# Moving the evacuation of the transposed spectral input from ScalarE to VectorE in the attention batches

A Trainium2 kernel in raw Bass, reviewed for correctness before it was run.

## The reference

~~~python
import numpy as np
import jax
import jax.numpy as jnp
def _softmax(x, axis=-1):
    return jax.nn.softmax(x, axis=axis)
def _gelu(x):
    return jax.nn.gelu(x, approximate=True)
def _silu(x):
    return jax.nn.silu(x)
def _sigmoid(x):
    return jax.nn.sigmoid(x)
def _layernorm(x, axis=-1, eps=1e-05):
    m = jnp.mean(x, axis=axis, keepdims=True)
    v = jnp.var(x, axis=axis, keepdims=True)
    return (x - m) / jnp.sqrt(v + eps)
def _scatter_add(tgt, idx, src, axis=0):
    return tgt.at[idx].add(src)
def _segment_sum(src, seg, n):
    return jax.ops.segment_sum(src, seg, n)
kernel_name = 'mk_macaron_d2_jaxref_r8_f95d7f'
def setup_inputs(seed: int=0):
    np.random.seed(seed)
    _w = jnp.asarray
    def _L0_attn_setup():
        import jax, jax.numpy as jnp
        import numpy as np
        B, T, D, H, R = (4, 512, 128, 16, 32)
        DH = D // H
        key = jax.random.key(seed)
        ks = jax.random.split(key, 5)
        s = 0.02
        return {'x': jax.random.normal(ks[0], (B, T, D), dtype=jnp.float32), 'Wq': jax.random.normal(ks[1], (D, D), dtype=jnp.float32) * s, 'bq': jnp.zeros((D,), dtype=jnp.float32), 'Wd': jax.random.normal(ks[2], (D, R), dtype=jnp.float32) * s, 'bd': jnp.zeros((R,), dtype=jnp.float32), 'Wu': jax.random.normal(ks[3], (R, 2 * D), dtype=jnp.float32) * s, 'bu': jnp.zeros((2 * D,), dtype=jnp.float32), 'Wo': jax.random.normal(ks[4], (D, D), dtype=jnp.float32) * s, 'bo': jnp.zeros((D,), dtype=jnp.float32)}
    _L0_attn_in = _L0_attn_setup()
    def _L0_ffn_setup():
        import jax, jax.numpy as jnp
        import numpy as np
        D_MODEL = 128
        key = jax.random.key(seed)
        k_x, k_w, k_a1, k_a2 = jax.random.split(key, 4)
        x = jax.random.normal(k_x, (4, 256, D_MODEL), dtype=jnp.float32)
        weight = jax.random.normal(k_w, (D_MODEL, D_MODEL), dtype=jnp.float32) * 0.02
        aux_weight1 = jax.random.normal(k_a1, (D_MODEL, D_MODEL), dtype=jnp.float32) * 0.02
        aux_weight2 = jax.random.normal(k_a2, (D_MODEL, D_MODEL), dtype=jnp.float32) * 0.02
        bias = jnp.zeros((D_MODEL,), dtype=jnp.float32)
        return {'x': x, 'weight': weight, 'aux_weight1': aux_weight1, 'aux_weight2': aux_weight2, 'bias': bias}
    _L0_ffn_in = _L0_ffn_setup()
    def _L1_attn_setup():
        import math
        import jax, jax.numpy as jnp
        import numpy as np
        B, C, D = (4, 256, 128)
        DQ = DV = 64
        H = 16
        key = jax.random.key(seed)
        kx, kq, kk, kv, kw = jax.random.split(key, 5)
        x = jax.random.normal(kx, (B, C, D), dtype=jnp.float32)
        Q = jax.random.normal(kq, (DQ, D, H), dtype=jnp.float32) / math.sqrt(D)
        K = jax.random.normal(kk, (DQ, D, H), dtype=jnp.float32) / math.sqrt(D)
        V = jax.random.normal(kv, (DV, D, H), dtype=jnp.float32) / math.sqrt(D)
        W = jax.random.normal(kw, (D, DV, H), dtype=jnp.float32) / math.sqrt(DV)
        return {'x': x, 'Q': Q, 'K': K, 'V': V, 'W': W}
    _L1_attn_in = _L1_attn_setup()
    def _L1_ffn_setup():
        import jax, jax.numpy as jnp
        import numpy as np
        B, N, D = (4, 256, 128)
        SPARSITY = 0.01
        key = jax.random.key(seed)
        k1, k2, k3 = jax.random.split(key, 3)
        x = jax.random.normal(k1, (B, N, D), dtype=jnp.float32)
        spatial = jax.random.normal(k2, (D, D), dtype=jnp.float32) * 0.02
        freq = jnp.fft.fft(spatial, axis=-1)
        k = int(D * SPARSITY)
        mag = jnp.abs(freq)
        kth = jax.lax.top_k(mag, k)[0][:, -1:]
        w_sparse = jnp.where(mag >= kth, freq, 0.0 + 0j)
        bias = jax.random.normal(k3, (D,), dtype=jnp.float32) * 0.01
        return {'x': x, 'w_freq_real': jnp.real(w_sparse).astype(jnp.float32), 'w_freq_imag': jnp.imag(w_sparse).astype(jnp.float32), 'bias': bias}
    _L1_ffn_in = _L1_ffn_setup()
    _d = {'L0_attn_x': _L0_attn_in['x'], 'L0_attn_Wq': _L0_attn_in['Wq'], 'L0_attn_bq': _L0_attn_in['bq'], 'L0_attn_Wd': _L0_attn_in['Wd'], 'L0_attn_bd': _L0_attn_in['bd'], 'L0_attn_Wu': _L0_attn_in['Wu'], 'L0_attn_bu': _L0_attn_in['bu'], 'L0_attn_Wo': _L0_attn_in['Wo'], 'L0_attn_bo': _L0_attn_in['bo'], 'L0_ffn_weight': _L0_ffn_in['weight'], 'L0_ffn_aux_weight1': _L0_ffn_in['aux_weight1'], 'L0_ffn_aux_weight2': _L0_ffn_in['aux_weight2'], 'L0_ffn_bias': _L0_ffn_in['bias'], 'L1_attn_Q': _L1_attn_in['Q'], 'L1_attn_K': _L1_attn_in['K'], 'L1_attn_V': _L1_attn_in['V'], 'L1_attn_W': _L1_attn_in['W'], 'L1_ffn_w_freq_real': _L1_ffn_in['w_freq_real'], 'L1_ffn_w_freq_imag': _L1_ffn_in['w_freq_imag'], 'L1_ffn_bias': _L1_ffn_in['bias']}
    _x0 = _d['L0_attn_x']
    _d['L0_attn_x'] = jax.random.normal(jax.random.fold_in(jax.random.key(seed), 1), (32, 256, 128), dtype=_x0.dtype)
    del _x0
    return _d
def reference(L0_attn_x, L0_attn_Wq, L0_attn_bq, L0_attn_Wd, L0_attn_bd, L0_attn_Wu, L0_attn_bu, L0_attn_Wo, L0_attn_bo, L0_ffn_weight, L0_ffn_aux_weight1, L0_ffn_aux_weight2, L0_ffn_bias, L1_attn_Q, L1_attn_K, L1_attn_V, L1_attn_W, L1_ffn_w_freq_real, L1_ffn_w_freq_imag, L1_ffn_bias):
    def _L0_attn_ref(x, Wq, bq, Wd, bd, Wu, bu, Wo, bo):
        import jax, jax.numpy as jnp
        import numpy as np
        B, T, D, H, R = (4, 512, 128, 16, 32)
        DH = D // H
        b, t = (x.shape[0], x.shape[1])
        q = (x @ Wq + bq).reshape(b, t, H, DH)
        kv = ((x @ Wd + bd) @ Wu + bu).reshape(b, t, H, 2 * DH)
        k, v = (kv[..., :DH], kv[..., DH:])
        q = jax.nn.elu(q) + 1.0
        k = jax.nn.elu(k) + 1.0
        context = jnp.einsum('bthd,bthe->bhde', k, v)
        out = jnp.einsum('bthd,bhde->bthe', q, context)
        k_sum = k.sum(axis=1)
        z = 1.0 / (jnp.einsum('bthd,bhd->bth', q, k_sum) + 1e-06)
        out = out * z[..., None]
        return out.reshape(b, t, D) @ Wo + bo
    def _L0_ffn_ref(x, weight, aux_weight1, aux_weight2, bias):
        import jax, jax.numpy as jnp
        import numpy as np
        D_MODEL = 128
        h = jnp.einsum('btc,cd->btd', x, weight)
        h = jnp.einsum('btc,cd->btd', h, aux_weight1)
        h = jnp.einsum('btc,cd->btd', h, aux_weight2)
        return jnp.tanh(h + bias)
    def _L1_attn_ref(x, Q, K, V, W):
        import math
        import jax, jax.numpy as jnp
        import numpy as np
        B, C, D = (4, 256, 128)
        DQ = DV = 64
        H = 16
        d_query, d_embed, num_heads = Q.shape
        d_value = V.shape[0]
        sq = math.sqrt(d_query / d_embed)
        sv = math.sqrt(d_value / d_embed)
        q = jnp.einsum('qdh,bcd->bhcq', Q, x) * sq
        k = jnp.einsum('qdh,bcd->bhcq', K, x) * sq
        v = jnp.einsum('vdh,bcd->bhcv', V, x) * sv
        att = jnp.einsum('bhcq,bhCq->bhcC', q, k) / d_query
        T = x.shape[1]
        causal = jnp.arange(T)[:, None] >= jnp.arange(T)[None, :]
        att = jnp.where(causal, att, -jnp.inf)
        p = jax.nn.softmax(att, axis=-1)
        y = jnp.einsum('bhcC,bhCv->bhcv', p, v)
        z = jnp.einsum('dvh,bhcv->bcd', W, y) * (math.sqrt(d_embed / d_value) / num_heads)
        return z
    def _L1_ffn_ref(x, w_freq_real, w_freq_imag, bias):
        import jax, jax.numpy as jnp
        import numpy as np
        B, N, D = (4, 256, 128)
        SPARSITY = 0.01
        w = jax.lax.complex(w_freq_real, w_freq_imag)
        x_freq = jnp.fft.fft(x, axis=-1)
        y_freq = jnp.einsum('bnd,do->bno', x_freq, w)
        y = jnp.real(jnp.fft.ifft(y_freq, axis=-1))
        return y + bias
    x = L0_attn_x
    x = x + 0.5 * _L0_ffn_ref(_layernorm(x, axis=-1), L0_ffn_weight, L0_ffn_aux_weight1, L0_ffn_aux_weight2, L0_ffn_bias)
    x = x + _L0_attn_ref(_layernorm(x, axis=-1), L0_attn_Wq, L0_attn_bq, L0_attn_Wd, L0_attn_bd, L0_attn_Wu, L0_attn_bu, L0_attn_Wo, L0_attn_bo)
    x = x + 0.5 * _L0_ffn_ref(_layernorm(x, axis=-1), L0_ffn_weight, L0_ffn_aux_weight1, L0_ffn_aux_weight2, L0_ffn_bias)
    x = x + 0.5 * _L1_ffn_ref(_layernorm(x, axis=-1), L1_ffn_w_freq_real, L1_ffn_w_freq_imag, L1_ffn_bias)
    x = x + _L1_attn_ref(_layernorm(x, axis=-1), L1_attn_Q, L1_attn_K, L1_attn_V, L1_attn_W)
    x = x + 0.5 * _L1_ffn_ref(_layernorm(x, axis=-1), L1_ffn_w_freq_real, L1_ffn_w_freq_imag, L1_ffn_bias)
    return x
_drawn_inputs = setup_inputs
def setup_inputs(seed=0):
    import zlib
    import numpy as np
    out = dict(_drawn_inputs(seed))
    spreads = {'L0_attn_bq': (0.0, 2.0),
     'L0_attn_bd': (0.0, 0.8),
     'L0_attn_bu': (0.0, 0.306),
     'L0_attn_bo': (0.0, 0.1),
     'L0_ffn_bias': (0.0, 0.1)}
    factors = {'L0_attn_Wq': 25.951,
     'L0_attn_Wd': 8.0,
     'L0_attn_Wu': 8.0,
     'L0_ffn_weight': 4.997,
     'L0_ffn_aux_weight1': 4.945,
     'L0_ffn_aux_weight2': 5.054,
     'L1_attn_Q': 8.0,
     'L1_attn_K': 8.0,
     'L1_ffn_bias': 6.131}
    for name, (base, spread) in spreads.items():
        noise = np.random.default_rng([zlib.crc32(name.encode()), seed]).standard_normal(out[name].shape)
        drawn = base * np.exp(spread * noise) if base else spread * noise
        out[name] = jnp.asarray(drawn.astype(out[name].dtype))
    for name, factor in factors.items():
        out[name] = (out[name] * factor).astype(out[name].dtype)
    return out
~~~

## The kernel before

This version passed the check below.

Parts that the change does not touch are left out, as marked.

~~~python
import concourse.bass as bass
import numpy as np
from concourse import mybir
from contextlib import ExitStack
F32 = mybir.dt.float32
F32R = mybir.dt.float32r
BF16 = mybir.dt.bfloat16
ALU = mybir.AluOpType
ACT = mybir.ActivationFunctionType
AX = mybir.AxisListType
B, T, D = 32, 256, 128
P = 128
TILES = B * T // P
BT = T // P
G = 16
GT = TILES // G
GB = B // G
GW = GT * D
H0, R = 16, 32
E0 = D // H0
H, DQ, DV = 16, 64, 64
PAIRS = H // 2
EPS = 1e-5
Z_EPS = 1e-6
MASKED = -3.0e38
SCORE_SCALE = 1.0 / D
OUT_SCALE = 1.0 / H
LEAD = 5
# ... lines 29 to 39 left out
def count(n):
    return n.i * n.step + n.base if isinstance(n, Count) else n
def phases(eng, plan, early={}):
    def turn(stages, t):
# ... lines 44 to 76 left out
def build(nc, x, Wq, bq, Wd, bd, Wu, bu, Wo, bo, W1, W2, W3, ffn_bias, Q, K, V, W, w_re, w_im, fft_bias, dft, out):
    ctx = ExitStack()
    with ctx:
        def sb(name, shape, dt=F32):
            return ctx.enter_context(nc.sbuf_tensor(name, shape, dt))
        def sem(name):
            return ctx.enter_context(nc.semaphore(name))
# ... lines 84 to 93 left out
        FFN_B, FFT_B, BO_B, KV_B = 0, D, 2 * D, 3 * D
# ... lines 95 to 115 left out
        z_bst = sb("z_bst", [P, BT, 6]); z_mv = sb("z_mv", [P, BT, 2]); z_veps = sb("z_veps", [P, BT])
        z_rstd = sb("z_rstd", [P, BT]); z_xn = sb("z_xn", [P, BT * D]); z_xT = sb("z_xT", [P, T])
        xn = sb("xn", [P, 2, GW])
        xT = sb("xT", [P, 2, GW])
# ... lines 120 to 136 left out
        ps = ctx.enter_context(nc.psum_tensor("ps", [P, 8, 512], F32))
# ... lines 138 to 154 left out
        pv_done = sem("pv_done"); y_ready = sem("y_ready")
        v_done = sem("v_done"); v_ready = sem("v_ready"); w_done = sem("w_done")
        xhi_ready = sem("xhi_ready"); xlo_ready = sem("xlo_ready")
        z_stats_done = sem("z_stats_done"); z_mv_ready = sem("z_mv_ready"); z_veps_ready = sem("z_veps_ready")
        z_rstd_ready = sem("z_rstd_ready"); z_xn_ready = sem("z_xn_ready"); z_tr_done = sem("z_tr_done")
        z_xT_ready = sem("z_xT_ready"); out_ready = sem("out_ready"); out_done = sem("out_done")
        block = ctx.enter_context(nc.Block())
        FFN_LOADS, SMALL_LOADS, BIAS_LOADS = 3, 9, 4
        X_LOADS = (0, 2, 5, G)
# ... lines 164 to 167 left out
        LIN_Q, LIN_KV, LIN_C, LIN_N, LIN_O = 1, 2, 4, 5, 7
        kv = ps[:, LIN_KV:LIN_KV + 2, :].rearrange("p b (t n) -> p (b t) n", n=2 * P)
        num_den = ps[:, LIN_N:LIN_N + 2, :].rearrange("p b (t n) -> p (b t) n", n=2 * P)
        BANK_OUT = 5
        def y_turned(g):
            return LIN_O if isinstance(g, int) and g == G - 1 else 0
        V_BANKS, W_BANKS = (4, 7), (0, 6)
        BANK_QK, BANK_S, BANK_X, BANK_T, BANK_Y = 0, 1, 5, 6, 7
        FIRST_V_BANKS = (BANK_X, BANK_T)
        FFN1, LIN, FFN2, SPEC1 = range(4)
        SOFT = 4 * G
        ACT_TILES = {FFN1: 2, LIN: 3, FFN2: 2, SPEC1: 2}
        X_TURN, LN_TURN, W_TURN, V_TURN, Z_TURN = 2, 4, 3, 6, 6
        def pr_of(p):
            return 0 if p % 2 == 0 else 1 + p % PAIRS // 2 % 2
        W_STEPS = ((0, 6), (6, 12), (12, 16))
        QK_SCALES = (SCORE_SCALE, 1.0)
# ... lines 185 to 276 left out
        def _(dve):
# ... lines 278 to 293 left out
            def bias_parts():
                dve.wait_ge(in_bias, 16 * BIAS_LOADS)
                rowstep(nc.vector.tensor_scalar(rows[:, FFT_B:FFT_B + D], rows[:, FFT_B:FFT_B + D], 0.5, None, ALU.mult))
                split(rows[:, 0:3 * D], 0, 3 * D)
                nc.vector.memset(kvrow[:, 0:1], 0.0).then_inc(bias_ready, 1)
            def bias_of_keys_values():
# ... lines 300 to 304 left out
                for s in range(2):
                    rowstep(nc.vector.tensor_tensor(kvrow[:, s * D:(s + 1) * D].rearrange("p (h e) -> p h e", e=E0),
                                                    ps[0:1, 7, s * D:(s + 1) * D].rearrange("p (h e) -> p h e", e=E0),
                                                    bu_kv[:, s], ALU.add))
                rowstep(nc.vector.tensor_scalar(kvrow[:, 0:D], kvrow[:, 0:D], 1.0, None, ALU.add))
                split(kvrow[:], KV_B, 2 * D)
                nc.vector.memset(rest[:, 0, 0:1], 0.0).then_inc(bias_ready, 1)
# ... lines 312 to 330 left out
            def g_stats(phase):
                def f(g, j):
                    if phase == FFN1 and isinstance(g, int) and g in X_LOADS:
                        dve.wait_ge(in_x[X_LOADS.index(g)], 16)
                    stats(g + phase * G, lambda t: xg(g, t, 1), GT, j, 0 if phase == FFN1 else g + ((phase - 1) * G + 1))
                return f
            def g_norm(phase):
# ... lines 338 to 372 left out
                nc.vector.tensor_tensor(cbd[:, :, 0:P], c[:, :, 0:P], head_mask[:], ALU.mult)
                nc.vector.tensor_tensor(cbd[:, :, P:], head_mask[:].rearrange("p b (h e) -> p b h e", e=E0)[:, :, :, 0],
                                        c[:, :, P:P + 1].to_broadcast([P, GB, H0]), ALU.mult).then_inc(cbd_ready, 1)
            def z_and_y(g, j):
                dve.wait_ge(nd_done, count(g + 1))
                nc.vector.tensor_scalar(den[:], num_den[:, :, P:P + H0], Z_EPS, None, ALU.add).then_inc(den_ready, 1)
                dve.wait_ge(den_ready, count(g + 1))
                nc.vector.reciprocal(zr[:], den[:]).then_inc(zr_ready, 1)
                dve.wait_ge(zr_ready, count(g + 1))
                if above_0(g):
                    dve.wait_ge(y0t_done, count(g))
                nc.vector.tensor_tensor(y0[:].rearrange("p t (h e) -> p t h e", e=E0),
                                        num_den[:, :, 0:P].rearrange("p t (h e) -> p t h e", e=E0),
                                        zr[:].unsqueeze(3).to_broadcast([P, GT, H0, E0]), ALU.mult).then_inc(y0_ready, 1)
            phases(dve, [[(3, g_norm(FFN1)), (5, g_stats(FFN1)), (0, add_tanh(0))],
                         [(1, context_mask), (1, phi_q), (4, g_norm(LIN)), (5, g_stats(LIN)), (3, x_lin_low), (2, phi_k), (1, z_and_y),
                          (0, add_bank(mm_done, G, lambda j: LIN_O))],
                         [(3, g_norm(FFN2)), (5, g_stats(FFN2)), (0, add_tanh(1))],
                         [(3, g_norm(SPEC1)), (5, g_stats(SPEC1)), (0, add_bank(mm_done, 3 * G, lambda j: BANK_OUT + j))]],
                   early={-2: bias_parts, 1: bias_of_keys_values})
            def ln_soft_stats(b, j):
                stats(b + SOFT, lambda t: xb(b, t, 1), BT, j, 4 * G)
            def ln_soft_norm(b, j):
                normalise(b + SOFT, lambda t: xb(b, t, 1), BT, j)
            def x_low(b, j):
                dve.wait_ge(xhi_ready, count(b + 1))
                if above_0(b - 2):
                    dve.wait_ge(z_xT_ready, count(b - 2))
                nc.vector.tensor_tensor(x_lo[:, j, :], ps[:, BANK_X, 0:T], x_hi[:, j, :].bitcast(F32), ALU.subtract).then_inc(xlo_ready, 1)
            def qk_low(n, j):
                dve.wait_ge(qkhi_ready, count(n + 1))
                if above_0(2 * n - 2):
                    dve.wait_ge(s_done, count(2 * n - 2))
                nc.vector.tensor_tensor(qk_lo[:, j], qk_raw[:, P:] if j == 0 else ps[:, BANK_QK, P:],
                                        qk_hi[:, j].bitcast(F32), ALU.subtract).then_inc(qklo_ready, 1)
            def mask_scores(n, j):
                if above_0(2 * n - 2):
                    dve.wait_ge(exp_ready, count(2 * n - 2))
                for h in range(2):
                    dve.wait_ge(s_done, count(2 * n + (1 + h)))
                    nc.vector.memset(pause[:, 2 * j + h:2 * j + h + 1], 0.0)
                    for qt in range(2):
                        w = (qt + 1) * P
                        o = ps[:, BANK_S + 2 * j + h, qt * P:qt * P + w]
                        last = nc.vector.tensor_tensor_reduce(o, o, mask[:, T - w:T], -1.0, -MASKED, ALU.add, ALU.min,
                                                              neg_max[:, j, 2 * h + qt:2 * h + qt + 1])
                    last.then_inc(max_ready, 1)
            def inv_sum(n, j):
                dve.wait_ge(exp_ready, count(2 * n + 2))
                if above_0(n - 1):
                    dve.wait_ge(pn_ready, count(n - 1))
                nc.vector.reciprocal(rinv[:, j, :], rsum[:, j, :]).then_inc(rinv_ready, 1)
            def probs_T(n, j):
                dve.wait_ge(pt_done, count(n + 1))
                if above_0(n - 1):
                    dve.wait_ge(pv_done, count(n - 1))
                nc.vector.tensor_copy(pT[:, j].rearrange("p h b q -> p (h b q)")[:, 0:512],
                                      ps[:, BANK_T, :]).then_inc(pTa_ready, 1)
            def values_copy(b, j, c):
                dve.wait_ge(v_done, count(4 * b + (c + 1)))
                if c == 0:
                    if above_0(PAIRS * (b - 1)):
                        dve.wait_ge(pv_done, count(PAIRS * (b - 1)))
                nc.vector.tensor_copy(vv[:, j, c % 2, 512 * (c // 2):512 * (c // 2) + 512], ps[:, BANK_X, :]).then_inc(v_ready, 1)
            def add_z(b, w_after=None):
                dve.wait_ge(w_done, count(b + 1 if w_after is None else w_after))
                nc.vector.tensor_tensor(xb(b), ps[:, BANK_X, 0:BT * D], xb(b), ALU.add).then_inc(x_ready, 1)
            def add_spectral(b, w_after):
                dve.wait_ge(w_done, count(w_after))
                nc.vector.tensor_tensor(xb(b), ps[:, BANK_X, BT * D:], xb(b), ALU.add).then_inc(out_ready, 1)
            def z_stats(b):
                dve.wait_ge(x_ready, count(b + (SOFT + 1)))
# ... lines 445 to 453 left out
            def z_norm(b, t):
                if t == 0:
                    dve.wait_ge(z_rstd_ready, count(b + 1))
                    if above_0(b):
                        dve.wait_ge(z_tr_done, count(b))
                nc.vector.tensor_scalar(z_xn[:, t * D:(t + 1) * D], xb(b, t, 1), z_mv[:, t, 0:1],
                                        z_rstd[:, t:t + 1], ALU.subtract, ALU.mult).then_inc(z_xn_ready, 1)
# ... lines 461 to 467 left out
            def v_low():
                for i in range(2):
                    dve.wait_ge(su_hi, count(4 + i + 1))
                    nc.vector.tensor_tensor(v_lo[:, 512 * i:512 * i + 512], ps[:, V_BANKS[i], :],
                                            v_hi[:, 512 * i:512 * i + 512].bitcast(F32), ALU.subtract).then_inc(su_lo, 1)
            ln_soft_stats(0, 0)
            ln_soft_norm(0, 0)
            ln_soft_stats(1, 1)
            qk_weights_low()
            x_low(0, 0)
            v_low()
            ln_soft_norm(1, 1)
            qk_low(0, 0)
            qk_low(1, 1)
            mask_scores(0, 0)
            mask_scores(1, 1)
            def batch(b, jb, first=False, last=False):
                for p in range(0, PAIRS, 2):
                    n = b * PAIRS + p
                    inv_sum(n, 0)
                    if p == 0 and above_0(b - 1):
                        z_norm(b - 2, 0)
                    if p == LN_TURN and has_batch(b + 2):
                        ln_soft_stats(b + 2, jb)
                    if p == Z_TURN and not first:
                        z_stats(b - 1)
                    if p == X_TURN and not last:
                        x_low(b + 1, 1 - jb)
                    if p == 0:
                        values_copy(b, jb, 2)
                    if p == V_TURN and not last:
                        values_copy(b + 1, 1 - jb, 0)
                    if not (first and p == 0):
                        probs_T(n - 1, 1)
                    if not (last and p == PAIRS - 2):
                        qk_low(n + 2, 0)
                    if p == 0 and above_0(b - 1):
                        z_norm(b - 2, 1)
                    if p + 1 == LN_TURN + 3 and has_batch(b + 2):
                        ln_soft_norm(b + 2, jb)
                    if not (last and p == PAIRS - 2):
                        qk_low(n + 3, 1)
                    if p + 1 == W_TURN + 2 and not first:
                        add_z(b - 1)
                        if above_0(b - 1):
                            add_spectral(b - 2, b)
                    probs_T(n, 0)
                    inv_sum(n + 1, 1)
                    if not (last and p == PAIRS - 2):
                        mask_scores(n + 2, 0)
                        mask_scores(n + 3, 1)
            batches(dve, batch)
            z_norm(B - 2, 0)
            z_norm(B - 2, 1)
            probs_T(B * PAIRS - 1, 1)
            add_spectral(B - 2, B)
            add_z(B - 1, B + 1)
            z_stats(B - 1)
            z_norm(B - 1, 0)
            z_norm(B - 1, 1)
            add_spectral(B - 1, B + 2)
        @block.scalar
        def _(act):
            for done, dst, src in ((in_bias, rows[:, FFN_B:FFN_B + D], ffn_bias.unsqueeze(0)), (in_small, bq_col[:], bq.unsqueeze(1)),
                                   (in_bias, rows[:, FFT_B:FFT_B + D], fft_bias.unsqueeze(0)),
                                   (in_bias, rows[:, BO_B:BO_B + D], bo.unsqueeze(0)), (in_bias, rows[:, KV_B:KV_B + 2 * D], bu.unsqueeze(0))):
                act.dma_start(dst, src).then_inc(done, 16)
            act.wait_ge(su_pe, 1)
            nc.scalar.copy(wt_s[:, 0:2, :].rearrange("p a d -> p (a d)"), ps[:, 0, 0:2 * D]).then_inc(su_ev, 1)
            act.wait_ge(su_pe, 2)
            nc.scalar.copy(w23[:], ps[:, 2, 0:D]).then_inc(su_ev, 1)
            act.wait_ge(su_pe, 3)
            nc.scalar.copy(wc[:], ps[:, 3, 0:D]).then_inc(su_ev, 1)
            def small_out():
                act.wait_ge(su_pe, 4)
                nc.scalar.copy(wt_s[0:R, 2, :], ps[0:R, 2, 0:D])
                nc.scalar.copy(abT[:, 0, :], ps[:, 3, 0:D])
                nc.scalar.mul(abT[:, 1, :], ps[:, 3, D:2 * D], -1.0).then_inc(su_ev, 1)
                act.wait_ge(su_pe, 5)
                nc.scalar.copy(wkv_hi[:], ps[:, 4, 0:2 * D])
                nc.scalar.copy(wq_hi[:], wq_s[:])
                nc.scalar.mul(circ[:], ps[:, 2, D:2 * D], 0.5 / D).then_inc(su_ev, 1)
            def qk_weights_high():
                for i in range(4):
                    act.wait_ge(su_pe, count(6 + i))
                    nc.scalar.mul(wqk_hi[:, i // 2, 512 * (i % 2):512 * (i % 2) + 512], ps[:, i, :], QK_SCALES[i // 2]).then_inc(su_hi, 1)
            def v_high():
                for i in range(2):
                    act.wait_ge(su_pe, count(10 + i))
                    nc.scalar.copy(v_hi[:, 512 * i:512 * i + 512], ps[:, V_BANKS[i], :]).then_inc(su_hi, 1)
            def w_out():
                for i in range(2):
                    act.wait_ge(su_pe, count(12 + i))
                    nc.scalar.mul(wz[:, 4 * i:4 * i + 4, :].rearrange("p h d -> p (h d)"), ps[:, W_BANKS[i], :], OUT_SCALE).then_inc(su_ev, 1)
            def act_norm(phase):
                def f(g, j):
                    n = g + phase * G
                    act.wait_ge(shift_ready, count(n + 1))
                    if above_0(n - 1):
                        act.wait_ge(tr_done, count(n - 1))
                    nc.scalar.copy(act_pause[:, j:j + 1], shift[:, j, 0:1])
                    for t in range(GT - ACT_TILES[phase], GT):
                        last = nc.scalar.activation(xn[:, j, t * D:(t + 1) * D], xg(g, t, 1), ACT.Identity,
# ... lines 571 to 573 left out
            def xT_out(phase):
                def f(g, j):
                    act.wait_ge(tr_done, count(g + (phase * G + 1)))
                    if phase == LIN and (isinstance(g, Count) or g >= 2):
                        act.wait_ge(q_done, count(g - 1))
                        act.wait_ge(kv_done, count(g - 1))
                    else:
                        if above_0(g + (phase * G - 1)):
                            act.wait_ge(mm_done, count(g + (phase * G - 1)))
                    if phase == LIN:
                        nc.scalar.copy(xl_hi[:, j, :], ps[:, 0, :]).then_inc(xT_ready, 1)
                    else:
                        nc.scalar.copy(xT[:, j, :], ps[:, j, :]).then_inc(xT_ready, 1)
                return f
            def tanh(phase, k):
# ... lines 589 to 594 left out
            def exp_k(g, j):
                act.wait_ge(kv_done, count(g + 1))
                if above_0(g):
                    act.wait_ge(phk_ready, count(g))
                nc.scalar.activation(ek[:], kv[:, :, 0:P], ACT.Exp, bias=-1.0).then_inc(ek_ready, 1)
            def values_lin(g, j):
                if above_0(g):
                    act.wait_ge(ctx_done, count(g))
                nc.scalar.copy(vones[:, :, 0:P], kv[:, :, P:2 * P]).then_inc(v0_ready, 1)
            def exp_q(g, j):
                act.wait_ge(q_done, count(g + 1))
                if above_0(g):
                    act.wait_ge(phq_ready, count(g))
                nc.scalar.activation(eq[:], ps[:, LIN_Q, :], ACT.Exp, bias=bq_col[:])
                nc.scalar.activation(rq[:], ps[:, LIN_Q, :], ACT.Relu, bias=bq_col[:]).then_inc(eq_ready, 1)
            def y0T_out(g, j):
                act.wait_ge(y0t_done, count(g + 1))
                act.wait_ge(mm_done, count(g + G))
                nc.scalar.copy(yT0[:], ps[:, y_turned(g), :]).then_inc(yT0_ready, 1)
            phases(act, [[(2, xT_out(FFN1)), (3, act_norm(FFN1)), (1, tanh(FFN1, 0))],
                         [(0, y0T_out), (4, act_norm(LIN)), (2, exp_k), (3, xT_out(LIN)), (2, values_lin), (2, exp_q)],
                         [(2, xT_out(FFN2)), (3, act_norm(FFN2)), (1, tanh(FFN2, 1))],
                         [(2, xT_out(SPEC1)), (3, act_norm(SPEC1))]],
                   early={0: small_out})
            def x_high(b, j):
                act.wait_ge(tr_done, count(b + (SOFT + 1)))
                if above_0(2 * PAIRS * (b - 1)):
                    act.wait_ge(s_done, count(2 * PAIRS * (b - 1)))
                nc.scalar.copy(x_hi[:, j, :], ps[:, BANK_X, 0:T]).then_inc(xhi_ready, 1)
            def qk_whole(n):
                act.wait_ge(qk_done, count(n + 1))
                if above_0(n - 1):
                    act.wait_ge(qklo_ready, count(n - 1))
                    act.wait_ge(s_done, count(2 * n - 2))
                nc.scalar.copy(qk_raw[:], ps[:, BANK_QK, :]).then_inc(qk_out, 1)
            def qk_high_even(n, evens):
                act.wait_ge(qk_out, count(evens))
                if above_0(2 * n - 2):
                    act.wait_ge(s_done, count(2 * n - 2))
                nc.scalar.copy(qk_hi[:, 0], qk_raw[:, P:]).then_inc(qkhi_ready, 1)
            def qk_high_odd(n):
                act.wait_ge(qk_done, count(n + 1))
                if above_0(2 * n - 2):
                    act.wait_ge(s_done, count(2 * n - 2))
                nc.scalar.copy(qk_odd[:], ps[:, BANK_QK, :].rearrange("p (s k) -> p s k", s=2)[:, :, 0:P])
                nc.scalar.copy(qk_hi[:, 1], ps[:, BANK_QK, P:]).then_inc(qkhi_ready, 1)
            def exp_head(n, j, h, buf):
                act.wait_ge(max_ready, count(2 * n + (1 + h)))
                if h == 0:
                    kept = n - 1 if buf == 0 else n - 3
                    if above_0(kept):
                        act.wait_ge(pt_done, count(kept))
                    if above_0(n - 1):
                        act.wait_ge(rinv_ready, count(n - 1))
                for qt in range(2):
                    w = (qt + 1) * P
                    at = 2 * h + qt
                    dst = pr[:, buf, h, 0, :] if qt == 0 else pr[:, buf, h, 1:3, :].rearrange("p b k -> p (b k)")
                    last = nc.scalar.activation(dst, ps[:, BANK_S + 2 * j + h, qt * P:qt * P + w], ACT.Exp,
                                                bias=neg_max[:, j, at:at + 1], scale=-1.0, accum_out=rsum[:, j, at:at + 1])
                last.then_inc(exp_ready, 1)
            def probs_T(n, j):
                act.wait_ge(pt_done, count(n + 1))
                if above_0(n - 1):
                    act.wait_ge(pv_done, count(n - 1))
                nc.scalar.copy(pT[:, j].rearrange("p h b q -> p (h b q)")[:, 512:768], ps[:, BANK_Y, j * T:(j + 1) * T]).then_inc(pTb_ready, 1)
            def values_out(b, j, c, bank=BANK_X):
                act.wait_ge(v_done, count(4 * b + (c + 1)))
                if c == 0:
                    if above_0(PAIRS * (b - 1)):
                        act.wait_ge(pv_done, count(PAIRS * (b - 1)))
                nc.scalar.copy(vv[:, j, c % 2, 512 * (c // 2):512 * (c // 2) + 512], ps[:, bank, :]).then_inc(v_ready, 1)
            def y_out(b, jb, p, first=False):
                act.wait_ge(pv_done, count(b * PAIRS + p))
                if p == 1 and above_0(b - 1):
                    act.wait_ge(w_done, count(b - 1))
                at = jb * PAIRS + p - 1
                if at > 0:
                    nc.scalar.copy(y_ring[:, (at - 1) * T:(at + 1) * T], ps[:, BANK_Y, :]).then_inc(y_ready, 1)
                else:
                    if not first:
                        nc.scalar.copy(yT[:, 1, PAIRS - 1, :], ps[:, BANK_Y, 0:T])
                    nc.scalar.copy(yT[:, 0, 0, :], ps[:, BANK_Y, T:2 * T]).then_inc(y_ready, 1)
            def last_y_out():
                act.wait_ge(pv_done, B * PAIRS)
                nc.scalar.copy(yT[:, 1, PAIRS - 1, :], ps[:, BANK_Y, 0:T]).then_inc(y_ready, 1)
            def z_xT_out(b, w_after=None):
                act.wait_ge(z_tr_done, count(b + 1))
                if above_0(b):
                    act.wait_ge(w_done, count(b + 1 if w_after is None else w_after))
                nc.scalar.copy(z_xT[:], ps[:, BANK_X, T:2 * T]).then_inc(z_xT_ready, 1)
            qk_weights_high()
            x_high(0, 0)
            v_high()
            w_out()
            qk_whole(0)
            qk_high_even(0, 1)
            for c in range(2):
                values_out(0, 0, c, FIRST_V_BANKS[c])
            qk_high_odd(1)
            exp_head(0, 0, 0, 0)
            exp_head(0, 0, 1, 0)
            def batch(b, jb, first=False, last=False):
                for p in range(0, PAIRS, 2):
                    n = b * PAIRS + p
                    if p > 0:
                        y_out(b, jb, p - 1, first)
                    elif not first:
                        y_out(b - 1, 1 - jb, PAIRS - 1)
                    if not (last and p == PAIRS - 2):
                        qk_whole(n + 2)
                    if p == X_TURN and not last:
                        x_high(b + 1, 1 - jb)
                    if p == X_TURN and above_0(b - 1):
                        z_xT_out(b - 2)
                    if not (last and p == PAIRS - 2):
                        qk_high_even(n + 2, b * (PAIRS // 2) + (p // 2 + 2))
                    exp_head(n + 1, 1, 0, pr_of(p + 1))
                    if not (first and p == 0):
                        probs_T(n - 1, 1)
                    if not (last and p == PAIRS - 2):
                        qk_high_odd(n + 3)
                    exp_head(n + 1, 1, 1, pr_of(p + 1))
                    if p == 0:
                        values_out(b, jb, 3)
                    if p == V_TURN and not last:
                        values_out(b + 1, 1 - jb, 1)
                    probs_T(n, 0)
                    if not (last and p == PAIRS - 2):
                        exp_head(n + 2, 0, 0, 0)
                        exp_head(n + 2, 0, 1, 0)
            batches(act, batch)
            y_out(B - 1, 1, PAIRS - 1)
            z_xT_out(B - 2)
            probs_T(B * PAIRS - 1, 1)
            last_y_out()
            z_xT_out(B - 1, B + 1)
        @block.tensor
        def _(pe):
            mm, tr = nc.tensor.matmul, nc.tensor.transpose
            wu_kv = wu_s[:].rearrange("r (h s e) -> r s h e", s=2, e=E0)
            pe.wait_ge(pool_const, 3)
            pe.wait_ge(in_ffn, 16 * FFN_LOADS)
            tr(ps[:, 0, 0:D], w123_s[:, 0, :], ident[:])
            tr(ps[:, 0, D:2 * D], w123_s[:, 1, :], ident[:]).then_inc(su_pe, 1)
            pe.wait_ge(su_ev, 1)
            mm(ps[:, 2, 0:D], wt_s[:, 1, :], w123_s[:, 2, :], start=True, stop=True).then_inc(su_pe, 1)
            pe.wait_ge(su_ev, 2)
            mm(ps[:, 3, 0:D], wt_s[:, 0, :], w23[:], start=True, stop=True).then_inc(su_pe, 1)
            pe.wait_ge(su_ev, 3)
            def small_products():
                pe.wait_ge(in_small, 16 * SMALL_LOADS)
                tr(ps[0:R, 2, 0:D], wd_s[:], ident[:])
                cos, sin, nsin = (dft_s[:, k, :] for k in range(3))
                mm(ps[:, 3, 0:D], wre_s[:], cos, start=True, stop=False, skip_group_check=True)
                mm(ps[:, 3, 0:D], wim_s[:], sin, start=False, stop=True, skip_group_check=True)
                mm(ps[:, 3, D:2 * D], wim_s[:], cos, start=True, stop=False, skip_group_check=True)
                mm(ps[:, 3, D:2 * D], wre_s[:], nsin, start=False, stop=True, skip_group_check=True).then_inc(su_pe, 1)
                pe.wait_ge(su_ev, 4)
                for s in range(2):
                    mm(ps[:, 4, s * D:(s + 1) * D], wt_s[0:R, 2, :], wu_kv[:, s], start=True, stop=True)
                for s in range(2):
                    mm(ps[0:1, 7, s * D:(s + 1) * D], bd_s[:], wu_kv[:, s], start=True, stop=True)
# ... lines 758 to 780 left out
            def transpose(phase):
                def f(g, j):
# ... lines 783 to 799 left out
                    for t in range(GT):
                        last = tr(ps[:, 0 if phase == LIN else j, t * P:(t + 1) * P], xn[:, j, t * D:(t + 1) * D], ident[:])
                    last.then_inc(tr_done, 1)
                return f
# ... lines 804 to 868 left out
            def y0_transpose(g, j):
                pe.wait_ge(y0_ready, count(g + 1))
                if y_turned(g) == LIN_O:
                    pe.wait_ge(x_ready, count(g + G))
                else:
                    pe.wait_ge(xllo_ready, count(g + 3) if isinstance(g, Count) else min(g + 3, G))
                for t in range(GT):
                    last = tr(ps[:, y_turned(g), t * P:(t + 1) * P], y0[:, t, :], ident[:])
# ... lines 877 to 892 left out
            def x_transpose(b, j):
                pe.wait_ge(xn_ready, count(b + (SOFT + 1)))
                for t in range(BT):
                    last = tr(ps[:, BANK_X, t * P:(t + 1) * P], xn[:, j, t * D:(t + 1) * D], ident[:])
                last.then_inc(tr_done, 1)
            def qk_product(n, p, jb, j):
# ... lines 899 to 905 left out
            def scores(n, jb, j):
# ... lines 907 to 909 left out
                for h in range(2):
                    of_head = slice(h * DQ, (h + 1) * DQ)
                    q, key = (qk_raw[of_head, 0:P], qk_raw[of_head, T:T + P]) if j == 0 else (qk_odd[of_head, 0, :], qk_odd[of_head, 1, :])
                    mm(ps[:, BANK_S + 2 * j + h, 0:P], q, key, start=True, stop=True, skip_group_check=True)
                for k, (q, key) in enumerate(((qk_hi, qk_hi), (qk_hi, qk_lo), (qk_lo, qk_hi))):
# ... lines 915 to 920 left out
            def probs_transpose(n, j, buf, y_calls):
# ... lines 922 to 924 left out
                for k in range(6):
                    if k == 4 and above_0(n):
                        pe.wait_ge(pTb_ready, count(n))
                        pe.wait_ge(y_ready, count(y_calls))
                    to = ps[:, BANK_T, k * P:(k + 1) * P] if k < 4 else ps[:, BANK_Y, j * T + (k - 4) * P:j * T + (k - 3) * P]
                    last = tr(to, pr[:, buf, k // 3, k % 3, :], ident[:])
                last.then_inc(pt_done, 1)
            def values(b, j, c, bank=BANK_X):
                at = slice(512 * (c // 2), 512 * (c // 2) + 512)
                tok = slice((c % 2) * P, (c % 2 + 1) * P)
# ... lines 935 to 937 left out
            def products(n, p, jb, j, half):
                pe.wait_ge(pTa_ready, count(n + 1))
                pe.wait_ge(pTb_ready, count(n + 1))
                for kt in range(BT):
                    for k in range(2):
                        h = 2 * p + k
                        last = mm(ps[k * DV:(k + 1) * DV, BANK_Y, half * T + kt * P:(half + 1) * T], vv[:, jb, kt, h * DV:(h + 1) * DV],
                                  pT[:, j, k, 0:2, :] if kt == 0 else pT[:, j, k, 2, :], start=(kt == 0), stop=(kt == 1),
                                  skip_group_check=True)
                last.then_inc(pv_done, 1)
            def project_out(b, j, steps, only=False):
                pe.wait_ge(y_ready, count(PAIRS // 2 * (b + 1) + 1))
                for k in range(*steps):
                    t, p = k // PAIRS, k % PAIRS
                    last = mm(ps[:, BANK_X, t * D:(t + 1) * D], yT[:, j, p, t * P:(t + 1) * P], wz[:, p, :],
                              start=(p == 0), stop=(p == PAIRS - 1), skip_group_check=True)
                if (only or not above_0(b)) and steps[1] == BT * PAIRS:
                    last.then_inc(w_done, 1)
            def spectral_transpose(b):
                pe.wait_ge(z_xn_ready, count(BT * b + BT))
                for t in range(BT):
                    last = tr(ps[:, BANK_X, T + t * P:T + (t + 1) * P], z_xn[:, t * D:(t + 1) * D], ident[:])
                last.then_inc(z_tr_done, 1)
            def spectral_product(b):
                o = ps[:, BANK_X, BT * D:]
                mm(o.rearrange("p (t d) -> p t d", d=D), ones_bf[:, 0:P],
                   bias_bf[:, FFT_B:FFT_B + D].unsqueeze(1).to_broadcast([P, BT, D]), start=True, stop=False, skip_group_check=True)
                for t in range(BT):
                    last = mm(o[:, t * D:(t + 1) * D], z_xT[:, t * P:(t + 1) * P], circ[:], start=False, stop=True,
                              skip_group_check=True)
                last.then_inc(w_done, 1)
            qk_weights()
            pe.wait_ge(x_ready, 4 * G)
# ... lines 971 to 985 left out
            def batch(b, jb, first=False, last=False):
                for p in range(PAIRS):
                    n, j = b * PAIRS + p, p % 2
                    if not (last and p >= PAIRS - 2):
                        if p % 2 == 0:
                            pe.wait_ge(qklo_ready, count(n + 2))
                        else:
                            pe.wait_ge(qk_out, count(b * (PAIRS // 2) + (p // 2 + 2)))
                        qk_product(n + 2, (p + 2) % PAIRS, jb if p + 2 < PAIRS else 1 - jb, j)
                    if p < 2:
                        pe.wait_ge(v_ready, count(4 * b + (p + 2)))
                        values(b, jb, p + 2)
                    if p == X_TURN:
                        pe.wait_ge(v_ready, count(4 * (b + 1)))
                        if above_0(b - 1):
# ... lines 1001 to 1003 left out
                    if p == W_TURN and not first:
                        if not last:
                            pe.wait_ge(xlo_ready, count(b + 2))
                        if above_0(b - 1):
                            pe.wait_ge(z_xT_ready, count(b - 1))
                    if W_TURN <= p < W_TURN + len(W_STEPS) and not first:
                        project_out(b - 1, 1 - jb, W_STEPS[p - W_TURN])
# ... lines 1011 to 1024 left out
                    if p % 2 == 1:
                        if not (last and p == PAIRS - 1):
                            scores(n + 1, jb if p + 1 < PAIRS else 1 - jb, 0)
                            scores(n + 2, jb if p + 2 < PAIRS else 1 - jb, 1)
                        pe.wait_ge(pTb_ready, count(n))
                        if p > 1:
# ... lines 1031 to 1037 left out
            probs_transpose(B * PAIRS - 1, 1, pr_of(PAIRS - 1), B * PAIRS // 2)
            pe.wait_ge(z_xT_ready, B - 1)
            spectral_product(B - 2)
            products(B * PAIRS - 1, PAIRS - 1, 1, 1, 0)
            pe.wait_ge(out_ready, B - 1)
            project_out(B - 1, 1, (0, BT * PAIRS), only=True)
            spectral_transpose(B - 1)
            pe.wait_ge(z_xT_ready, B)
            spectral_product(B - 1)
_INS = ["L0_attn_x", "L0_attn_Wq", "L0_attn_bq", "L0_attn_Wd", "L0_attn_bd", "L0_attn_Wu", "L0_attn_bu",
        "L0_attn_Wo", "L0_attn_bo", "L0_ffn_weight", "L0_ffn_aux_weight1", "L0_ffn_aux_weight2", "L0_ffn_bias",
        "L1_attn_Q", "L1_attn_K", "L1_attn_V", "L1_attn_W", "L1_ffn_w_freq_real", "L1_ffn_w_freq_imag", "L1_ffn_bias"]
def dft_tables():
    a = 2 * np.pi / D * (np.arange(D)[:, None] * np.arange(D)[None, :] % D)
    return np.concatenate([np.cos(a), np.sin(a), -np.sin(a)], axis=1).astype(np.float32)
def kernel(**inputs):
# ... lines 1054 to 1057 left out
    for name in _INS:
        a = np.ascontiguousarray(inputs[name])
        arrays[name] = a
        args.append(nc.dram_tensor(name, a.shape, mybir.dt.from_np(a.dtype), kind="ExternalInput").ap())
    arrays["dft"] = dft_tables()
    args.append(nc.dram_tensor("dft", (D, 3 * D), F32, kind="ExternalInput").ap())
    args.append(nc.dram_tensor("out", (B, T, D), F32, kind="ExternalOutput").ap())
# ... lines 1065 to 1068 left out
~~~

## The change

The copy `z_xT_out`, which moves the transposed, normalised activations of the final spectral layer from PSUM bank 5 into `z_xT`, is taken off ScalarE and given to VectorE. ScalarE carries the exponentials and many other PSUM copies, so this should lighten its stream. In each batch VectorE does the copy at `X_TURN`, just before `x_low`. The `z_xT_ready` wait moves from `x_low` to `x_high`, so that ScalarE enters the shared bank only after VectorE has left it. The two copies of the tail move to the matching places in VectorE's epilogue.

~~~diff
--- before.py
+++ after.py
@@ -395,11 +395,14 @@
             def ln_soft_norm(b, j):
                 normalise(b + SOFT, lambda t: xb(b, t, 1), BT, j)
             def x_low(b, j):
                 dve.wait_ge(xhi_ready, count(b + 1))
-                if above_0(b - 2):
-                    dve.wait_ge(z_xT_ready, count(b - 2))
                 nc.vector.tensor_tensor(x_lo[:, j, :], ps[:, BANK_X, 0:T], x_hi[:, j, :].bitcast(F32), ALU.subtract).then_inc(xlo_ready, 1)
+            def z_xT_out(b, w_after=None):
+                dve.wait_ge(z_tr_done, count(b + 1))
+                if above_0(b):
+                    dve.wait_ge(w_done, count(b + 1 if w_after is None else w_after))
+                nc.vector.tensor_copy(z_xT[:], ps[:, BANK_X, T:2 * T]).then_inc(z_xT_ready, 1)
             def qk_low(n, j):
                 dve.wait_ge(qkhi_ready, count(n + 1))
                 if above_0(2 * n - 2):
                     dve.wait_ge(s_done, count(2 * n - 2))
@@ -490,8 +493,10 @@
                     if p == LN_TURN and has_batch(b + 2):
                         ln_soft_stats(b + 2, jb)
                     if p == Z_TURN and not first:
                         z_stats(b - 1)
+                    if p == X_TURN and above_0(b - 1):
+                        z_xT_out(b - 2)
                     if p == X_TURN and not last:
                         x_low(b + 1, 1 - jb)
                     if p == 0:
                         values_copy(b, jb, 2)
@@ -518,14 +523,16 @@
                         mask_scores(n + 3, 1)
             batches(dve, batch)
             z_norm(B - 2, 0)
             z_norm(B - 2, 1)
+            z_xT_out(B - 2)
             probs_T(B * PAIRS - 1, 1)
             add_spectral(B - 2, B)
             add_z(B - 1, B + 1)
             z_stats(B - 1)
             z_norm(B - 1, 0)
             z_norm(B - 1, 1)
+            z_xT_out(B - 1, B + 1)
             add_spectral(B - 1, B + 2)
         @block.scalar
         def _(act):
             for done, dst, src in ((in_bias, rows[:, FFN_B:FFN_B + D], ffn_bias.unsqueeze(0)), (in_small, bq_col[:], bq.unsqueeze(1)),
@@ -617,8 +624,10 @@
                          [(2, xT_out(SPEC1)), (3, act_norm(SPEC1))]],
                    early={0: small_out})
             def x_high(b, j):
                 act.wait_ge(tr_done, count(b + (SOFT + 1)))
+                if above_0(b - 2):
+                    act.wait_ge(z_xT_ready, count(b - 2))
                 if above_0(2 * PAIRS * (b - 1)):
                     act.wait_ge(s_done, count(2 * PAIRS * (b - 1)))
                 nc.scalar.copy(x_hi[:, j, :], ps[:, BANK_X, 0:T]).then_inc(xhi_ready, 1)
             def qk_whole(n):
@@ -677,13 +686,8 @@
                     nc.scalar.copy(yT[:, 0, 0, :], ps[:, BANK_Y, T:2 * T]).then_inc(y_ready, 1)
             def last_y_out():
                 act.wait_ge(pv_done, B * PAIRS)
                 nc.scalar.copy(yT[:, 1, PAIRS - 1, :], ps[:, BANK_Y, 0:T]).then_inc(y_ready, 1)
-            def z_xT_out(b, w_after=None):
-                act.wait_ge(z_tr_done, count(b + 1))
-                if above_0(b):
-                    act.wait_ge(w_done, count(b + 1 if w_after is None else w_after))
-                nc.scalar.copy(z_xT[:], ps[:, BANK_X, T:2 * T]).then_inc(z_xT_ready, 1)
             qk_weights_high()
             x_high(0, 0)
             v_high()
             w_out()
@@ -704,10 +708,8 @@
                     if not (last and p == PAIRS - 2):
                         qk_whole(n + 2)
                     if p == X_TURN and not last:
                         x_high(b + 1, 1 - jb)
-                    if p == X_TURN and above_0(b - 1):
-                        z_xT_out(b - 2)
                     if not (last and p == PAIRS - 2):
                         qk_high_even(n + 2, b * (PAIRS // 2) + (p // 2 + 2))
                     exp_head(n + 1, 1, 0, pr_of(p + 1))
                     if not (first and p == 0):
@@ -724,12 +726,10 @@
                         exp_head(n + 2, 0, 0, 0)
                         exp_head(n + 2, 0, 1, 0)
             batches(act, batch)
             y_out(B - 1, 1, PAIRS - 1)
-            z_xT_out(B - 2)
             probs_T(B * PAIRS - 1, 1)
             last_y_out()
-            z_xT_out(B - 1, B + 1)
         @block.tensor
         def _(pe):
             mm, tr = nc.tensor.matmul, nc.tensor.transpose
             wu_kv = wu_s[:].rearrange("r (h s e) -> r s h e", s=2, e=E0)
~~~

## The check

The check is the build for the chip, then a run in the instruction-level simulator with its race detector on. The run must end, and the outputs must be finite and agree with the reference within bounds. The ways it can end:

A. it passes
B. a data race: two accesses to the same memory (SBUF, PSUM or DRAM) that nothing orders, a PSUM bank conflict among them
C. a semaphore race: a wait that different increments can meet, or an increment or clear that is not ordered with a wait and can change what the wait sees
D. deadlock or hang: instructions wait on each other for ever, whether the build finds the cycle, the simulator stops, or the run times out
E. NaN or inf turns up in an output or on the way
F. wrong values: finite, but they differ from the reference by more than the check allows
G. a read of memory that was never written or still holds another tile's data, or an access out of bounds
H. the build refuses the kernel: no space, an operand or instruction that the hardware rules do not allow, or a check of the builder such as low-precision accumulation
I. the chip stops the program with an error

## The review, before the run

**Bank 5 at `X_TURN` (least trusted).** `BANK_X` holds two things at this turn. `x_transpose(b + 1)` fills columns 0:256 and `spectral_transpose(b - 2)` fills columns 256:512, both on all 128 partitions.

The PE lines at this turn are partly hidden. After the `v_ready` wait comes `if above_0(b - 1):`, the condition of the spectral work, followed by three omitted lines. They fit `spectral_transpose(b - 2)`, `if not last:`, `x_transpose(...)`.

The old version supports that order. Its `x_high` waited on `tr_done` but not on `z_tr_done`, so bank 5 was quiet for ScalarE only if the spectral transpose came first.

In the old version ScalarE ran `x_high(b + 1)` and then `z_xT_out(b - 2)`. The second inherited the first's `tr_done` wait, so both transposes had finished before anything read the bank.

The new copy on VectorE waits on `dve.wait_ge(z_tr_done, count(b + 1))` and an old `w_done` value. Neither covers `x_transpose`. In batch 2, `z_tr_done` reaches 1 after `spectral_transpose(0)`. PE goes straight on to `x_transpose(3)`, whose only wait is `xn_ready`, met a batch earlier. VectorE may then read `ps[:, BANK_X, T:2 * T]` while PE writes `ps[:, BANK_X, 0:T]`.

Other paths that could order the two:
- `mask_scores(n + 3, 1)` of turn 0 waits on `s_done`, which shows only that PE reached the scores at the end of p = 1.
- `inv_sum(n, 0)` waits on exponentials that ScalarE issued in its turn 0, also before PE's turn 2.
- `x_high` waits on `tr_done`, but it now runs after `z_xT_out`, so it adds nothing.

Nothing orders `x_transpose(b + 1)` against `z_xT_out(b - 2)` for b = 2 to 30. The columns are disjoint. The Trainium skill's PSUM page says that a TensorE write and a VectorE read of one bank and quadrant collide even at disjoint columns.

The old kernel kept the bank exclusive to that degree. `x_low` waited on `z_xT_ready` only to keep two reads of different columns apart.

**ScalarE against VectorE on bank 5.** `x_high(b + 1)` waits for `z_xT_ready >= b - 1`, which `z_xT_out(b - 2)` supplies, and `x_low` waits on `xhi_ready`. The guards match: `above_0(b - 1)` in both places. Safe.

**PE reuse of bank 5.** At `W_TURN` PE waits on `xlo_ready` and on `z_xT_ready >= b - 1`. Safe.

**`z_xT` in SBUF.** The copy overwrites what `spectral_product(b - 3)` read. `w_done` is 1 from `project_out(0)` plus one per batch from 2 on, so it is b - 1 after batch b - 1. The copy waits for exactly b - 1. Safe.

**Deadlock.** VectorE stops at `X_TURN` until PE's spectral transpose. That needs `qklo_ready`, `v_ready` and `z_xn_ready` from turn 0, all issued earlier. ScalarE then waits on VectorE, whose earlier `inv_sum` needs exponentials from ScalarE's previous turn and `pn_ready` at n - 1. No cycle.

**Tail.** `z_xT_out(B - 2)` needs `w_done >= B - 1`, which holds after the last batch. `z_xT_out(B - 1, B + 1)` comes after `z_norm(B - 1, 1)` and before `add_spectral(B - 1, B + 2)`. PE waits for `z_xT_ready` B - 1 and then B. The counts match, and no `x_transpose` remains in the tail.

**Semaphores.** `z_xT_ready` still has one incrementing engine and rises by one per batch, B in all.

**Operands and numerics.** This is a 256-column fp32 copy from PSUM to SBUF with one PSUM input, which VectorE allows. The values equal those of ScalarE's copy.

The remaining doubt is the hidden PE order, and whether the detector judges bank conflicts by ordering or by actual overlap in time.

A 0.20, B 0.73, C 0.01, D 0.03, E 0.003, F 0.012, G 0.005, H 0.005, I 0.005.

Forecast: B.

## The result

The version failed with a data race.

~~~text
PsumBankConflict: PSUM bank conflict (core 0): DVE READ(ps) and the earlier PE WRITE(ps) both use PSUM bank 5, partitions 0-31, and nothing orders them: the earlier instruction is PE instruction #1629 and engine DVE is only synchronized with PE instructions through #1627. Two engines may not access one 2048-byte PSUM bank within the same 32-partition quadrant at the same time, reads included and whether or not their bytes overlap (here partitions 0-127 on PE and 0-127 on DVE): the bank is one single-ported RAM per partition and the hardware does not arbitrate. On trn2 the NEFF runs to completion and NRT reports TRAINIUM_NC_ERROR_TYPE_PSUM_COLLISION (NRT_EXEC_COMPLETED_WITH_ERR, code 1004), a colliding read can return corrupted data and a colliding Activation or DVE write is mostly dropped; measured for every pairing of a PE write, an Activation read or write and a DVE read or write in one block, clean across quadrants and across banks. Order the two with a semaphore wait, or put them on different banks. (neuron-cc's scheduler fences such pairs, in a pass concourse does not run; Tile serializes the accesses to each PSUM bank.)
Prior Instruction I-7164 :  PE Matmult out=[dt.float32@ps_set+2688:[[4096, 128], [1, 128]]] in=[dt.float32@ident_set:[[128, 128], [1, 128]], dt.float32@xn_set+640:[[1024, 128], [1, 128]]] start_tensor_calc=True stop_tensor_calc=True is_transpose=True tile_size=(128, 128) tile_position=(0, 0)  update:S[tr_done]++1
Current Instruction I-2687 : DVE TensorCopy wait:S[w_done]>=R[DVE_tmp_2603] out=[dt.float32@z_xT_set:[[256, 128], [1, 256]]] in=[dt.float32@ps_set+2816:[[4096, 128], [1, 256]]]  update:S[z_xT_ready]++1
~~~

## The repair

A later version passed the same check. Against the failing version:

~~~diff
--- before.py
+++ after.py
@@ -991,22 +991,22 @@
                             pe.wait_ge(qklo_ready, count(n + 2))
                         else:
                             pe.wait_ge(qk_out, count(b * (PAIRS // 2) + (p // 2 + 2)))
                         qk_product(n + 2, (p + 2) % PAIRS, jb if p + 2 < PAIRS else 1 - jb, j)
                     if p < 2:
                         pe.wait_ge(v_ready, count(4 * b + (p + 2)))
                         values(b, jb, p + 2)
                     if p == X_TURN:
                         pe.wait_ge(v_ready, count(4 * (b + 1)))
+                        if not last:
+                            x_transpose(b + 1, 1 - jb)
                         if above_0(b - 1):
                             spectral_transpose(b - 2)
-                        if not last:
-                            x_transpose(b + 1, 1 - jb)
                     if p == W_TURN and not first:
                         if not last:
                             pe.wait_ge(xlo_ready, count(b + 2))
                         if above_0(b - 1):
                             pe.wait_ge(z_xT_ready, count(b - 1))
                     if W_TURN <= p < W_TURN + len(W_STEPS) and not first:
                         project_out(b - 1, 1 - jb, W_STEPS[p - W_TURN])
                     if p == W_TURN + len(W_STEPS) - 1 and above_0(b - 1):
                         spectral_product(b - 2)
~~~

## Why

**The fault.** Bank 5 (`BANK_X`) takes two PE results at `X_TURN`: `spectral_transpose(b - 2)` in columns 256:512 and `x_transpose(b + 1, 1 - jb)` in columns 0:256. The minus lines of the repair show the failing order on PE: spectral first, x second.

The change put the reader of the first result on VectorE. That reader waits on `dve.wait_ge(z_tr_done, count(b + 1))` and, under `above_0(b)`, on `w_done`. PE raises `z_tr_done` at its last spectral transpose and then writes the same bank again for `x_transpose`. The semaphore raised at the last of those later writes is `tr_done`, and before the copy VectorE waits for no count of it that covers them.

Before the change, ScalarE ran `x_high(b + 1, 1 - jb)` and then `z_xT_out(b - 2)` in one stream. The `tr_done` wait in `x_high` came first and covered both transposes. Moving the copy lost that wait. The `z_xT_ready` wait moved into `x_high` orders ScalarE behind VectorE and says nothing about PE.

**The message.** `ps_set+2816` is 5 × 512 + 256, the columns that `z_xT_out` reads. `ps_set+2688` is 5 × 512 + 128, the second block of `x_transpose`. `xn_set+640` is 512 + 128, so `j` is 1 and `t` is 1, and `update:S[tr_done]++1` confirms the last transpose of that call.

VectorE is "only synchronized with PE instructions through #1627". `x_transpose` issues BT = 2 transposes. This fits #1628 and #1629 being the two x transposes, and #1627 the last spectral one, which raises `z_tr_done`. The columns do not overlap; the conflict is over the bank and quadrant.

**The repair.** The two added lines put `x_transpose(b + 1, 1 - jb)` ahead of `spectral_transpose(b - 2)`, and the two removed lines take out the old place. Now `z_tr_done` is the later of the two increments. PE matmuls complete in program order (the Trainium skill, "TensorE: Matmul & The Clock Gate"), so the existing VectorE wait covers both writes.

ScalarE stays ordered. `x_high(b + 1)` waits for `z_xT_ready` at b - 1, which `z_xT_out(b - 2)` supplies after both transposes. In batches 0 and 1 no spectral transpose runs and `tr_done` suffices; in the last batch there is no `x_transpose`.

Both transposes stay below `pe.wait_ge(v_ready, count(4 * (b + 1)))`, so the bank is drained of values before either writes. This cures the ordering and does not merely silence the check: every bank-5 write at this turn now precedes a semaphore that the reader waits on. The other printed lines of that diff are context. The waits at `W_TURN` and the two tail calls have no part in the fault.

**Not settled.** The batch at which the detector stopped is not shown. The wait value is a register, and `batches` and `above_0` are left out. An odd buffer for b + 1 means that b is even, and no more than that. An added `tr_done` wait in `z_xT_out`, in the batches that run an `x_transpose`, should also order the pair; in the last batch, which has none, a wait for the next count would never be met. Not run.

## On a chip

It can do harm on a chip whenever PE is still writing the x transposes while VectorE reads. The Trainium skill, "PSUM — Partial Sum Buffer", reports that a TensorE write and a VectorE read of one bank and quadrant collide even at disjoint columns: the run ends with status 1004 and the read mostly returns wrong data, here into `z_xT` and so into the output. Whether the two overlap in time in this kernel is not shown; no chip run is given.

## The review in hindsight

The review named the fault and the letter. The deciding step was to ask what the old ScalarE order had supplied: "the second inherited the first's `tr_done` wait, so both transposes had finished before anything read the bank". It then asked whether the new waits replaced that, and found "Neither covers `x_transpose`".

The PE order stood in omitted lines. It was inferred soundly: the old `x_high` had no `z_tr_done` wait, so the spectral transpose had to come first. The repair's minus lines confirm this. The review also closed the indirect paths through `s_done`, the exponentials and `x_high`, which the message bears out with "only synchronized with PE instructions through #1627".

The example of batch 2 is illustrative only. The copy in the message carries a `w_done` wait, which `z_xT_out(0)` would lack if `above_0(0)` is false there, so the reported trip may be a later one. The argument does not depend on it.

## What to carry to other kernels

When an operation moves to another engine, list the waits it inherited from earlier instructions in its old stream, and check that each is restated on the new engine or covered by a wait that the operation already has there. For a PSUM reader, find the last write to the whole bank and quadrant, not just to the columns read, and check that the semaphore waited on is raised at or after that write. If TensorE makes several writes into a bank, putting the one whose semaphore the first reader waits on last can cover them all for that reader without a new wait; a reader that waits on an earlier write's semaphore must then be ordered behind the last write too, as `x_high` is here through `z_xT_ready`.
